# Two-layer gated cross-attention with ternary and mixture-of-experts feed-forward blocks

A Trainium2 kernel in raw Bass, and a series of changes to it. Each change is traced through the code, then its result is given.

The attention part runs one software-pipelined body per batch: two leading bodies, a hardware loop over batch pairs, and three trailing bodies switched by the flags `exp`, `mx_on`, `prep`, `vals` and `epi`. In each body TensorE walks 104 units: `qk(u)` fills one of three `scores` banks, ScalarE exponentiates it into one of four `probs` slots, and `values` consumes that slot three units later into one of two `pv` banks, so the last three units finish in the following body. Between these, 128 chunk matmuls write two rotating `rowmax` banks for the next batch, and VectorE reduces them to row maxima. The sync engine refills the key and query halves of the current parity for the batch two ahead once `half_done` allows it. Inside this block the engines are ordered by counting semaphores, which the bodies lower again by fixed amounts.

## The inputs

The reference program's inputs, by name, type and shape:

~~~text
x: float32 [16, 256, 128]
ctx_1024: float32 [16, 1601, 128]
mask_BxS2_bf1: bool [16, 1601]
mask_Bx1xSxS2_ik1: int32 [16, 1, 256, 1601]
g_xattn: float32 [2]
g_ffn: float32 [2]
L0_xattn_Wq: float32 [128, 128]
L0_xattn_bq: float32 [128]
L0_xattn_Wk: float32 [128, 128]
L0_xattn_bk: float32 [128]
L0_xattn_Wv: float32 [128, 128]
L0_xattn_bv: float32 [128]
L0_xattn_Wo: float32 [128, 128]
L0_xattn_bo: float32 [128]
L0_ffn_W_fc: float32 [512, 128]
L0_ffn_ln_w: float32 [512]
L0_ffn_ln_b: float32 [512]
L0_ffn_W_proj: float32 [128, 512]
L1_xattn_Wq: float32 [128, 128]
L1_xattn_Wk: float32 [128, 128]
L1_xattn_Wv: float32 [128, 128]
L1_xattn_Wo: float32 [128, 128]
L1_xattn_bo: float32 [128]
L1_ffn_router_w: float32 [128, 8]
L1_ffn_w1: float32 [8, 128, 256]
L1_ffn_w3: float32 [8, 128, 256]
L1_ffn_w2: float32 [8, 256, 128]
~~~

## The kernel

This version passes the check below. Parts that the changes do not touch are left out, as marked.

~~~python
from contextlib import ExitStack
import concourse.bass as bass
from concourse import mybir
from concourse.alu_op_type import AluOpType as ALU
B, S, D = 16, 256, 128
S2 = 1601
H, DH = 16, 8
P = 128
QT = S // P
KT = -(-S2 // P)
S2P = KT * P
NT = B * QT
FF = 512
NE, FE = 8, 256
HP = H // 2
K_PARTS = (0, 1, 0, 1, 2, 0)
Q_PARTS = (0, 0, 1, 1, 0, 2)
NPROD = len(K_PARTS)
ROWS_OF_HEADS = 2 * DH
MAX_ROW = NPROD * ROWS_OF_HEADS
BIAS_ROW = MAX_ROW + 6
SCALE = float(DH) ** -0.5
LN_EPS = 1e-5
GAMMA_EPS = 1e-6
MASKED = -(2.0 ** 100)
PADDED = -(2.0 ** 120)
F32 = mybir.dt.float32
BF16 = mybir.dt.bfloat16
I32 = mybir.dt.int32
U8 = mybir.dt.uint8
ACT = mybir.ActivationFunctionType
AX = mybir.AxisListType
GROUPS = HP // 2
UNITS = GROUPS * KT * 2
HALF = UNITS // 2
KW = (401, 400, 400, 400)
KO = (0, 401, 801, 1201)
CHUNKS = HP * 2 * QT * 4
LAG = 3
NSB = 3
NPB = 4
NRB = 2
def chunk_slot(n):
    return n * 101 // CHUNKS
def chunks_at(u):
    return [n for n in range(CHUNKS) if chunk_slot(n) == u]
def unit(u):
    g, r = divmod(u, 2 * KT)
    return g, r // 2, 2 * g + r % 2, r % 2
AT_EPI = (6, 9)
AT_MAX_B = 12
AT_EPI_T = 18
AT_EPI_W = 21
AT_XN = 25
AT_Q = 28
AT_KP = (31, 34, 37, 40)
AT_MAX_A = 54
AT_V = (60, 63, 66, 69)
AT_MASK = (72, 76, 80, 84)
AT_Q_HI, AT_Q_MID = 30, 36
AT_K_HI, AT_K_MID = 44, 56
VT = ((0, 4), (4, 8), (8, 12), (12, 13))
def layer_norm_stats(nc, block, x, bn, mv, ve, rstd, minus_half, ve_ready, rstd_ready, x_in=None):
    def on_vector(dve):
        if x_in is not None:
            dve.wait_ge(x_in, 16)
        for t in range(NT):
# ... lines 68 to 71 left out
        dve.drain()
        nc.vector.tensor_scalar(ve[:], mv[:, :, 1], LN_EPS, None, ALU.add).then_inc(ve_ready, 1)
        dve.wait_ge(rstd_ready, 1)
    def on_gpsimd(pool):
        nc.gpsimd.memset(minus_half[:], -0.5)
        pool.drain()
        pool.wait_ge(ve_ready, 1)
        nc.gpsimd.tensor_tensor(rstd[:], ve[:], minus_half[:], ALU.pow).then_inc(rstd_ready, 1)
    return on_vector, on_gpsimd
def attention(nc, layer, x, stats, ident, ident_bf, head_of, row_of, d, scratch):
    first = layer == 0
    with ExitStack() as ctx:
        def sb(name, shape, dt):
            return ctx.enter_context(nc.sbuf_tensor(f"a{layer}_{name}", shape, dt))
        def pb(name, shape, dt=F32):
            return ctx.enter_context(nc.psum_tensor(f"a{layer}_{name}", shape, dt))
        def sem(name):
            return ctx.enter_context(nc.semaphore(f"a{layer}_{name}"))
        bn, mv, ve, rstd, minus_half = stats
        kx = sb("kx", [P, 2, HP, S2P], BF16)
        qx = sb("qx", [P, 2, HP, 2, S], BF16)
        vx = sb("vx", [P, 2, KT, H, DH + 1], F32)
        ctxT = sb("ctxT", [P, 2, S2], F32)
        kf = sb("kf", [P, S2], F32)
# ... lines 96 to 99 left out
        qparts = sb("qparts", [P, 3, 2, S], BF16)
        probs = sb("probs", [P, NPB, 2 * S], F32)
        outT = sb("outT", [P, GROUPS, S], F32)
        attn = sb("attn", [P, QT, D], F32)
        attnT = sb("attnT", [P, S], F32)
# ... lines 105 to 122 left out
        if first:
# ... lines 124 to 127 left out
            bias = sb("bias", [B + 1, S2P], BF16)
        else:
            mask_in = sb("mask_in", [P, QT, S2], I32)
            mbias = sb("mbias", [P, 2, QT, S2], BF16)
            mbiasT = sb("mbiasT", [P, 2, KT, S], BF16)
            masked = sb("masked", [P, 2, KW[0]], BF16)
        rowmax = [pb(f"rowmax{i}", [P, 512]) for i in range(NRB)]
        scores = [pb(f"scores{i}", [P, 512]) for i in range(NSB)]
        pv = [pb(f"pv{i}", [P, 512]) for i in range(2)]
        shared = pb("shared", [P, 512])
        shared_bf = shared[:, :].bitcast(BF16)
        loaded = sem("loaded")
        x_in = sem("x_in")
        zeroed = sem("zeroed")
        zeros_kept = sem("zeros_kept")
        bias_ready = sem("bias_ready")
        ready = sem("ready")
        ve_ready, rstd_ready = sem("ve_ready"), sem("rstd_ready")
        scores_ready = sem("scores_ready")
        probs_ready = sem("probs_ready")
        probs_used = sem("probs_used")
        tail_ready = sem("tail_ready")
        tail_used = sem("tail_used")
        rowmax_ready = sem("rowmax_ready")
        rowmax_read = sem("rowmax_read")
        shared_act = sem("shared_act")
        shared_dve = sem("shared_dve")
        shared_read = sem("shared_read")
        group_copied = sem("group_copied")
        half_done = sem("half_done")
        parts_in = [sem("parts_in0"), sem("parts_in1")]
        ctx_in = [sem("ctx_in0"), sem("ctx_in1")]
        mask_landed = sem("mask_landed")
        mbias_ready = sem("mbias_ready")
        mbias_free = sem("mbias_free")
        kf_ready = sem("kf_ready")
        km_ready = sem("km_ready")
        khi_ready = sem("khi_ready")
        kr_ready = sem("kr_ready")
        kmid_ready = sem("kmid_ready")
        ksplit = sem("ksplit")
# ... lines 169 to 178 left out
        NPARTS_DMA = 16 * (2 * NPROD + 2)
        with nc.Block() as block:
            stats_dve, stats_pool = layer_norm_stats(nc, block, x, bn, mv, ve, rstd, minus_half,
                                                     ve_ready, rstd_ready, x_in if first else None)
            @block.sync
            def _(sp):
                n = 0
                if first:
                    sp.dma_start(x[:, QT:, :], d["x"].rearrange("b (t p) c -> p (b t) c", p=P)).then_inc(x_in, 16)
                    sp.dma_start(all_keep[:, :], d["keep"]).then_inc(loaded, 16)
                    sp.dma_start(bv[:, :], d["bv"].partition_broadcast(P)).then_inc(loaded, 16)
                    sp.dma_start(bq[:, :], d["bq"]).then_inc(loaded, 16)
                    sp.dma_start(bk[:, :], d["bk"]).then_inc(loaded, 16)
                    n = 4
                for w, name in ((wq, "wq"), (wk, "wk"), (wv, "wv"), (wo, "wo")):
                    sp.dma_start(w[:, :], d[name]).then_inc(loaded, 16)
                sp.dma_start(bo[:, :], d["bo"].partition_broadcast(P)).then_inc(loaded, 16)
                sp.dma_start(gate[:, :], d["gate"].partition_broadcast(P)).then_inc(loaded, 16)
                sp.wait_ge(loaded, 16 * (n + 6))
                sp.wait_ge(zeroed, 1)
                for par in range(2):
                    sp.dma_start(qscr[par, 3].rearrange("p c q -> (p c) q"), qparts[:, 0].rearrange("p j q -> p (j q)"))\
                      .then_inc(zeros_kept, 16)
                if first:
                    sp.wait_ge(bias_ready, 1)
                    sp.dma_start(bscr, bias[:, :]).then_inc(zeros_kept, 16)
                    sp.dma_start(keepscr, ones_kept[:, :]).then_inc(zeros_kept, 16)
                    sp.wait_ge(zeros_kept, 64)
                else:
                    sp.wait_ge(zeros_kept, 32)
            @block.vector
            def _(dve):
                nc.vector.memset(kx[:], 0.0)
                nc.vector.memset(pv[0][:], 0.0)
                nc.vector.memset(pv[1][:], 0.0)
                nc.vector.memset(probs[:], 1.0)
                nc.vector.memset(outT[:], 1.0)
                dve.drain()
                nc.vector.memset(qparts[:], 0.0).then_inc(zeroed, 1)
                if first:
                    nc.vector.memset(bias[:], 0.0)
                    dve.drain()
                    nc.vector.memset(bias[:, S2:S2P], PADDED)
                    dve.wait_ge(loaded, 16 * 10)
                    nc.vector.tensor_copy(ones_kept[:, :], all_keep[:, :])
                    nc.vector.tensor_scalar(bias[0:B, 0:S2], all_keep[:, :], -1.0, -MASKED,
                                            ALU.add, ALU.mult)
                    dve.drain()
                    nc.vector.tensor_scalar(bq2[:, :], head_of[:, :], bq[:, 0:1], None, ALU.mult)\
                        .then_inc(bias_ready, 1)
                else:
                    nc.vector.memset(bk[:], 0.0)
                    nc.vector.memset(bq2[:], 0.0)
                stats_dve(dve)
            @block.scalar
            def _(act):
                act.wait_ge(loaded, 16 * (10 if first else 6))
                nc.scalar.activation(tgate[:, :], gate[:, :], ACT.Tanh)
            @block.gpsimd
            def _(pool):
                nc.gpsimd.memset(qx[:], 0.0)
                nc.gpsimd.memset(vx[:], 0.0)
                if not first:
                    nc.gpsimd.memset(mbiasT[:], 0.0)
                pool.drain()
                nc.gpsimd.memset(vx[:, :, 0:KT - 1, :, DH:DH + 1], 1.0)
                pool.drain()
                nc.gpsimd.memset(vx[0:S2 - (KT - 1) * P, :, KT - 1, :, DH:DH + 1], 1.0)
                pool.drain()
                nc.gpsimd.memset(qx[MAX_ROW:BIAS_ROW + 1], 1.0)
                pool.drain()
                nc.gpsimd.memset(qx[MAX_ROW:BIAS_ROW], 0.0)
                pool.wait_ge(zeroed, 1)
                pool.drain()
                nc.gpsimd.memset(kx[MAX_ROW:BIAS_ROW], 1.0)
                pool.drain()
                stats_pool(pool)
        def pe_body(par, exp, mx_on, prep, vals, epi):
            nxt = 1 - par
            rounds = [0]
            def shared_free():
                if rounds[0]:
                    pe.wait_ge(shared_read, rounds[0])
                rounds[0] += 1
            def qk(u):
                g, t, p, _ = unit(u)
                out = scores[u % NSB][:, :]
                mm = nc.tensor.matmul(out, kx[:, par, p, t * P:(t + 1) * P], qx[:, par, p, :, :],
                                      start=True, stop=first)
                if not first:
                    mm = nc.tensor.matmul(out, ident_bf[:, :],
                                          mbiasT[:, par, t:t + 1, :].broadcast_to([P, 2, S]),
                                          start=False, stop=True)
                mm.then_inc(scores_ready, 1)
            def values(u, of=par):
                g, t, p, a = unit(u)
                if t == 0 and a == 0:
                    if g == 0:
                        pe.wait_ge(group_copied, GROUPS - 1)
                    if g >= 2:
                        pe.wait_ge(group_copied, g - 1)
                for j in range(2):
                    row = 32 * (2 * a + j)
                    mm = nc.tensor.matmul(pv[g % 2][row:row + DH + 1, 0:S], vx[:, of, t, 2 * p + j, :],
                                          probs[:, u % NPB, j * S:(j + 1) * S],
                                          start=(t == 0), stop=(t == KT - 1), skip_group_check=True)
                    if j == 0 and u in (HALF - LAG + 1, UNITS - LAG - 1):
                        mm.then_inc(half_done, 1)
                mm.then_inc(probs_used if u < UNITS - LAG else tail_used, 1)
            def chunk(n):
                p, j, qt, c = n // 16, n // 8 % 2, n // 4 % 2, n % 4
                if n == 0:
                    pe.wait_ge(parts_in[0], NPARTS_DMA)
                    pe.sem_inc(parts_in[0], -NPARTS_DMA)
                if n == CHUNKS // 2:
                    pe.wait_ge(parts_in[1], NPARTS_DMA)
                    pe.sem_inc(parts_in[1], -NPARTS_DMA)
                if n >= NRB:
                    pe.wait_ge(rowmax_read, n - NRB + 1)
                nc.tensor.matmul(rowmax[n % NRB][:, 0:KW[c]], qx[:, nxt, p, j, qt * P:(qt + 1) * P],
                                 kx[:, nxt, p, KO[c]:KO[c] + KW[c]], start=True, stop=True)\
                    .then_inc(rowmax_ready, 1)
                if not exp and n in (1, CHUNKS // 2 + 1):
                    pe.drain().then_inc(half_done, 1)
            def put_maxima(par_of, half, waits):
                pe.wait_ge(nparts_ready, waits)
                shared_free()
                for p in range(HP // 2):
                    for qt in range(QT):
                        o = (p * QT + qt) * P
                        mm = nc.tensor.transpose(shared_bf[0:6, o:o + P],
                                                 nparts[:, qt, p, :, :], ident_bf[:, :])
                mm.then_inc(shared_act, 1)
            nmax = [0]
            for u in range(UNITS):
                if epi and u < LAG:
                    pe.wait_ge(tail_ready, min(u + 2, LAG))
                    if u == LAG - 1:
                        pe.sem_inc(tail_ready, -LAG)
                if exp and u >= LAG:
                    pe.wait_ge(probs_ready, u - LAG + 1)
                if exp:
                    qk(u)
                if mx_on:
                    for n in chunks_at(u):
                        chunk(n)
                if epi and u < LAG:
                    values(UNITS - LAG + u, nxt)
                if exp and u >= LAG:
                    values(u - LAG)
                if epi and u == AT_EPI[0]:
                    pe.wait_ge(group_copied, GROUPS)
                    pe.sem_inc(group_copied, -GROUPS)
                if epi and u in AT_EPI:
                    qt = AT_EPI.index(u)
                    shared_free()
                    for g in range(GROUPS):
                        mm = nc.tensor.transpose(shared[:, g * P:(g + 1) * P],
                                                 outT[:, g, qt * P:(qt + 1) * P], ident[:, :])
                    mm.then_inc(shared_dve, 1)
                if exp and u == AT_MAX_B:
                    nmax[0] += 1
                    put_maxima(par, 1, nmax[0])
                if epi and u == AT_EPI_T:
                    pe.wait_ge(attn_ready, 1)
                    shared_free()
                    for qt in range(QT):
                        mm = nc.tensor.transpose(shared[:, qt * P:(qt + 1) * P], attn[:, qt, :], ident[:, :])
                    mm.then_inc(shared_act, 1)
                if epi and u == AT_EPI_W:
                    shared_free()
                    for qt in range(QT):
                        mm = nc.tensor.matmul(shared[:, qt * P:(qt + 1) * P],
                                              attnT[:, qt * P:(qt + 1) * P], wo[:, :], start=True, stop=True)
                    mm.then_inc(shared_dve, 1)
                if prep and u == AT_XN:
                    pe.wait_ge(xn_ready, 1)
                    shared_free()
                    for qt in range(QT):
                        mm = nc.tensor.transpose(shared[:, qt * P:(qt + 1) * P], xn[:, qt, :], ident[:, :])
                    mm.then_inc(shared_act, 1)
                if prep and u == AT_Q:
                    shared_free()
                    nc.tensor.matmul(shared[:, 0:S], wq[:, :], xnT[:, :], start=True, stop=True)\
                        .then_inc(shared_act, 1)
                if prep and u in AT_KP:
# ... lines 365 to 369 left out
                    nc.tensor.matmul(shared[:, 0:KW[i]], wk[:, :], ctxT[:, par, KO[i]:KO[i] + KW[i]],
                                     start=True, stop=True).then_inc(shared_act, 1)
                if mx_on and u == AT_MAX_A:
                    nmax[0] += 1
                    put_maxima(nxt, 0, nmax[0])
                if vals and u in AT_V:
                    shared_free()
                    for t in range(*VT[AT_V.index(u)]):
                        w = min(P, S2 - t * P)
                        o = t % 4 * P
                        mm = nc.tensor.matmul(shared[0:w, o:o + D], ctxT[:, nxt, t * P:t * P + w],
                                              wv[:, :], start=True, stop=True)
                    mm.then_inc(shared_act, 1)
                if vals and not first and u in AT_MASK:
                    shared_free()
                    for t in range(*VT[AT_MASK.index(u)]):
                        w = min(P, S2 - t * P)
                        for qt in range(QT):
                            o = (t % 4 * QT + qt) * P
                            mm = nc.tensor.transpose(shared_bf[0:w, o:o + P],
                                                     mbias[:, nxt, qt, t * P:t * P + w], ident_bf[:, :])
                    mm.then_inc(shared_act, 1)
            if mx_on and not exp:
                pe.drain().then_inc(half_done, 1)
            if exp:
                pe.sem_inc(probs_ready, -(UNITS - LAG))
            if mx_on:
                pe.wait_ge(rowmax_read, CHUNKS)
                pe.sem_inc(rowmax_read, -CHUNKS)
            if rounds[0]:
                pe.wait_ge(shared_read, rounds[0])
                pe.sem_inc(shared_read, -rounds[0])
            if nmax[0]:
                pe.sem_inc(nparts_ready, -nmax[0])
            if epi:
                pe.sem_inc(attn_ready, -1)
            if prep:
                pe.sem_inc(xn_ready, -1)
        def act_body(par, exp, mx_on, prep, vals, epi):
            nxt = 1 - par
            rounds = [0]
            def shared_full():
                rounds[0] += 1
                act.wait_ge(shared_act, rounds[0])
            def put_maxima(par_of, half, i):
                if i == 0:
                    shared_full()
                j, pp = i // 2, i % 2
                ins = nc.scalar.activation(
                    qx[MAX_ROW:BIAS_ROW, par_of, 4 * half + 2 * pp:4 * half + 2 * pp + 2, j, :],
                    shared_bf[0:6, 512 * pp:512 * (pp + 1)].rearrange("r (p q) -> r p q", q=S), ACT.Copy,
                    scale=row_of[0:6, j:j + 1])
                if i == 3:
                    ins.then_inc(shared_read, 1)
            def group(g):
                if g < GROUPS - 1:
                    act.wait_ge(probs_used, 2 * KT * (g + 1))
                else:
                    act.wait_ge(tail_used, LAG)
                    act.sem_inc(tail_used, -LAG)
                nc.scalar.copy(outT[:, g, :], pv[g % 2][:, 0:S]).then_inc(group_copied, 1)
            if epi:
                act.wait_ge(probs_used, UNITS - LAG)
                act.sem_inc(probs_used, -(UNITS - LAG))
            for u in range(UNITS):
                if exp:
                    act.wait_ge(scores_ready, u + 1)
                    if u >= NPB:
                        act.wait_ge(probs_used, u - NPB + 1)
                    elif epi and u:
                        act.wait_ge(tail_used, u)
                    nc.scalar.activation(probs[:, u % NPB, :], scores[u % NSB][:, :], ACT.Exp, scale=SCALE)\
                        .then_inc(probs_ready if u < UNITS - LAG else tail_ready, 1)
                if epi and u == NPB - 1:
                    group(GROUPS - 1)
                if exp and u > LAG + 1 and (u - LAG - 1) % (2 * KT) == 2 * KT - 1:
                    group((u - LAG - 1) // (2 * KT))
                if exp and AT_MAX_B <= u < AT_MAX_B + 4:
                    put_maxima(par, 1, u - AT_MAX_B)
                if epi and u == AT_EPI_T:
                    shared_full()
                    nc.scalar.copy(attnT[:, :], shared[:, 0:S]).then_inc(shared_read, 1)
                if prep and u == AT_XN:
                    shared_full()
                    nc.scalar.copy(xnT[:, :], shared[:, 0:S]).then_inc(shared_read, 1)
                if prep and u == AT_Q:
                    shared_full()
                    for j in range(2):
                        ins = nc.scalar.activation(qf[:, j, :], shared[:, 0:S], ACT.Identity,
                                                   scale=head_of[:, j:j + 1], bias=bq2[:, j:j + 1])
                    ins.then_inc(shared_read, 1)
                if prep and u == AT_Q_HI:
                    act.wait_ge(parts_free, 1)
                    act.sem_inc(parts_free, -1)
# ... lines 464 to 484 left out
                if prep and AT_K_MID <= u < AT_K_MID + 4:
# ... lines 486 to 490 left out
                    if i == 3:
                        ins.then_inc(kmid_ready, 1)
                if mx_on and AT_MAX_A <= u < AT_MAX_A + 4:
                    put_maxima(nxt, 0, u - AT_MAX_A)
                if vals and u in AT_V:
                    a, b = VT[AT_V.index(u)]
                    w = min(P, S2 - a * P)
                    shared_full()
                    nc.scalar.copy(vx[0:w, nxt, a:b, :, 0:DH],
                                   shared[0:w, 0:(b - a) * D].rearrange("k (t h e) -> k t h e", h=H, e=DH))\
                        .then_inc(shared_read, 1)
                if vals and not first and u in AT_MASK:
                    a, b = VT[AT_MASK.index(u)]
                    w = min(P, S2 - a * P)
                    shared_full()
                    nc.scalar.copy(mbiasT[0:w, nxt, a:b, :],
                                   shared_bf[0:w, 0:(b - a) * S].rearrange("k (t q) -> k t q", q=S))\
                        .then_inc(shared_read, 1)
            if exp:
                act.sem_inc(scores_ready, -UNITS)
            if rounds[0]:
                act.sem_inc(shared_act, -rounds[0])
        def dve_body(par, exp, mx_on, prep, vals, epi, b):
            nxt = 1 - par
            rounds = [0]
            def shared_full():
                rounds[0] += 1
                dve.wait_ge(shared_dve, rounds[0])
            def split_maxima(half):
                dve.drain()
                nc.vector.tensor_reduce(nm[:], mx[:, :, 4 * half:4 * half + 4, :, :], AX.X, ALU.max, negate=True)
                dve.drain()
                nc.vector.tensor_copy(nparts[:, :, :, :, 0], nm[:])
# ... lines 524 to 528 left out
                nc.vector.tensor_tensor(nparts[:, :, :, :, 2], nr[:], nparts[:, :, :, :, 1], ALU.subtract)\
                    .then_inc(nparts_ready, 1)
            if exp:
                split_maxima(1)
            for u in range(UNITS):
                if mx_on:
                    for n in chunks_at(u):
                        p, j, qt, c = n // 16, n // 8 % 2, n // 4 % 2, n % 4
                        dve.wait_ge(rowmax_ready, n + 1)
                        src, dst = rowmax[n % NRB][:, 0:KW[c]], mx[:, qt, p, j, c:c + 1]
                        if first:
                            nc.vector.tensor_reduce(dst, src, AX.X, ALU.max).then_inc(rowmax_read, 1)
                        else:
                            if n == 0:
                                dve.wait_ge(mbias_ready, 1)
                                dve.sem_inc(mbias_ready, -1)
                            nc.vector.tensor_tensor_reduce(masked[:, n % 2, 0:KW[c]], src,
                                                           mbias[:, nxt, qt, KO[c]:KO[c] + KW[c]], 1.0, PADDED, ALU.add, ALU.max, dst)\
                                .then_inc(rowmax_read, 1)
                    if CHUNKS // 2 - 1 in chunks_at(u):
                        split_maxima(0)
                if epi and u in AT_EPI:
                    qt = AT_EPI.index(u)
                    shared_full()
# ... lines 553 to 560 left out
                    if first:
                        ins = nc.vector.tensor_tensor(attn[:, qt, :], attn[:, qt, :], bv[:, :], ALU.add)
                        if qt == 1:
                            ins.then_inc(attn_ready, 1)
                    elif qt == 1:
                        dve.drain().then_inc(attn_ready, 1)
                if epi and u == AT_EPI_W:
                    shared_full()
                    nc.vector.tensor_tensor(step[:], shared[:, 0:S].rearrange("q (t c) -> q t c", t=QT),
# ... lines 570 to 583 left out
            if rounds[0]:
                dve.sem_inc(shared_dve, -rounds[0])
            if mx_on:
                dve.sem_inc(rowmax_ready, -CHUNKS)
                if not first:
                    dve.drain().then_inc(mbias_free, 1)
        def pool_body(par, exp, mx_on, prep, vals, epi):
            if not prep:
                return
            if not first:
                pool.wait_ge(mask_landed, 16)
# ... lines 595 to 621 left out
            nc.gpsimd.tensor_tensor(kparts[:, 2, :], kr[:, :], kparts[:, 1, :], ALU.subtract).then_inc(ksplit, 1)
        def sp_body(par, exp, mx_on, prep, vals, epi, b):
            if prep:
                sp.dma_start(ctxT[:, par, :], d["ctxT"][bass.ds(b + 2, 1)].rearrange("a p k -> p (a k)"))\
                    .then_inc(ctx_in[par], 16)
                if first:
                    sp.dma_start(keep[:, :], keepscr[bass.ds(b + 2, 1), :].broadcast_to([P, S2]))\
                        .then_inc(mask_landed, 16)
                else:
                    sp.dma_start(mask_in[:, :, :], d["mask"][bass.ds(b + 2, 1)]
                                 .rearrange("a (t p) k -> p (a t) k", p=P)).then_inc(mask_landed, 16)
# ... lines 633 to 642 left out
            for half in range(2):
                if exp or mx_on:
                    sp.wait_ge(half_done, half + 1)
                if prep:
# ... lines 647 to 654 left out
                    sp.dma_start(qx[MAX_ROW:BIAS_ROW, par, ps].rearrange("c p j q -> c p (j q)"),
                                 qscr[par, 3, ps, 0:6].rearrange("p c q -> c p q")).then_inc(parts_in[half], 16)
                    row = bass.ds(b + 2, 1) if first else slice(B, B + 1)
                    sp.dma_start(kx[BIAS_ROW:BIAS_ROW + 1, par, ps, :],
                                 bscr[row, :].unsqueeze(1).broadcast_to([1, 4, S2P]))\
                        .then_inc(parts_in[half], 16)
            if exp:
                sp.sem_inc(half_done, -2)
            elif mx_on:
                sp.wait_ge(half_done, 3)
                sp.sem_inc(half_done, -3)
        pe = act = dve = pool = sp = None
        before = [(-2, dict(exp=0, mx_on=0, prep=1, vals=0, epi=0)),
                  (-1, dict(exp=0, mx_on=1, prep=1, vals=1, epi=0))]
        steady = dict(exp=1, mx_on=1, prep=1, vals=1, epi=1)
        after = [(B - 2, dict(exp=1, mx_on=1, prep=0, vals=1, epi=1)),
                 (B - 1, dict(exp=1, mx_on=0, prep=0, vals=0, epi=1)),
                 (B, dict(exp=0, mx_on=0, prep=0, vals=0, epi=1))]
        def whole(eng, body, with_batch):
            def one(b, par, flags):
                if with_batch:
                    body(par, b=b, **flags)
                else:
                    body(par, **flags)
            for b, flags in before:
                one(b, b % 2, flags)
            with eng.Fori(0, (B - 2) // 2) as i:
                for par in range(2):
                    one(i * 2 + par, par, steady)
            for b, flags in after:
                one(b, b % 2, flags)
        with nc.Block() as block:
            @block.tensor
            def _(eng):
                nonlocal pe
                pe = eng
                pe.sem_inc(probs_used, UNITS - LAG)
                whole(eng, pe_body, False)
            @block.scalar
            def _(eng):
                nonlocal act
                act = eng
                act.sem_inc(tail_ready, LAG)
                act.sem_inc(group_copied, GROUPS - 1)
                whole(eng, act_body, False)
            @block.vector
            def _(eng):
                nonlocal dve
                dve = eng
                whole(eng, dve_body, True)
            @block.gpsimd
            def _(eng):
                nonlocal pool
                pool = eng
                pool.sem_inc(mbias_free, 2)
                whole(eng, pool_body, False)
            @block.sync
            def _(eng):
                nonlocal sp
                sp = eng
                sp.sem_inc(parts_free, 1)
                whole(eng, sp_body, True)
                sp.drain()
def ternary_ffn(nc, x, stats, ident, d):
    FC = FF // P
    LANES = 4
    with ExitStack() as ctx:
        def sb(name, shape, dt=F32):
            return ctx.enter_context(nc.sbuf_tensor(f"f0_{name}", shape, dt))
        def sem(name):
            return ctx.enter_context(nc.semaphore(f"f0_{name}"))
# ... lines 726 to 747 left out
        pa = [ctx.enter_context(nc.psum_tensor(f"f0_pa{i}", [P, 512], F32)) for i in range(LANES)]
        pb = [ctx.enter_context(nc.psum_tensor(f"f0_pb{i}", [P, 512], F32)) for i in range(LANES)]
# ... lines 750 to 764 left out
        with nc.Block() as block:
# ... lines 766 to 768 left out
            def _(sp):
                sp.dma_start(w[0][:, :], d["w_fcT"]).then_inc(loaded, 16)
                sp.dma_start(w[1][:, :, :], d["w_projT"].rearrange("(c p) d -> p c d", p=P)).then_inc(loaded, 16)
                sp.dma_start(lw[:, :], d["ln_w"]).then_inc(loaded, 16)
                sp.dma_start(lb[:, :], d["ln_b"]).then_inc(loaded, 16)
                sp.dma_start(gate[:, :], d["gate"].partition_broadcast(P)).then_inc(loaded, 16)
            @block.tensor
            def _(pe):
                pe.wait_ge(mag_ready, 1)
                nc.tensor.matmul(pa[0][:, 0:2], ones[:, :], part[:, :], start=True, stop=True)\
                    .then_inc(sums_ready, 1)
                pe.wait_ge(w_ready, 1)
                with pe.Fori(0, NT // LANES):
                    for i in range(LANES):
                        pe.wait_ge(xn_ready, i + 1)
                        nc.tensor.transpose(pa[i][:, 0:P], xn[:, i, :], ident[:, :]).then_inc(xnT_ready, 1)
                    for i in range(LANES):
                        pe.wait_ge(xnT_copied, i + 1)
                        nc.tensor.matmul(pb[i][:, :], xnT[:, i, :], w[0][:, :], start=True, stop=True)\
                            .then_inc(fc_ready, 1)
                    for i in range(LANES):
                        pe.wait_ge(hn_ready, i + 1)
                        for c in range(FC):
                            mm = nc.tensor.transpose(pa[i][:, c * P:(c + 1) * P],
                                                     hn[:, i, c * P:(c + 1) * P], ident[:, :])
                        mm.then_inc(hT_ready, 1)
                    for i in range(LANES):
                        pe.wait_ge(hT_copied, i + 1)
                        for c in range(FC):
                            mm = nc.tensor.matmul(pb[i][:, 0:D], hT[:, i, c, :], w[1][:, c, :],
                                                  start=(c == 0), stop=(c == FC - 1))
                        mm.then_inc(proj_ready, 1)
                    pe.wait_ge(proj_read, LANES)
                    for s in (xn_ready, xnT_copied, hn_ready, hT_copied, proj_read):
                        pe.sem_inc(s, -LANES)
            @block.scalar
            def _(act):
                act.wait_ge(loaded, 80)
                nc.scalar.activation(tgate[:, :], gate[:, :], ACT.Tanh)
                with act.Fori(0, NT // LANES):
                    for i in range(LANES):
                        act.wait_ge(xnT_ready, i + 1)
                        nc.scalar.copy(xnT[:, i, :], pa[i][:, 0:P]).then_inc(xnT_copied, 1)
                    for i in range(LANES):
                        act.wait_ge(fc_ready, i + 1)
                        nc.scalar.activation(h[:, i, :], pb[i][:, :], ACT.Gelu).then_inc(gelu_ready, 1)
                    for i in range(LANES):
                        act.wait_ge(hT_ready, i + 1)
                        for c in range(FC):
                            ins = nc.scalar.activation(hT[:, i, c, :], pa[i][:, c * P:(c + 1) * P], ACT.Identity,
                                                       scale=lw[:, c:c + 1], bias=lb[:, c:c + 1])
                        ins.then_inc(hT_copied, 1)
                    for s in (xnT_ready, fc_ready, hT_ready):
                        act.sem_inc(s, -LANES)
            @block.gpsimd
            def _(pool):
                stats_pool(pool)
                with pool.Fori(0, NT // LANES):
                    for i in range(LANES):
                        pool.wait_ge(hve_ready, i + 1)
                        nc.gpsimd.tensor_tensor(hrs[:, i:i + 1], hve[:, i:i + 1], minus_half[:, i:i + 1], ALU.pow)\
                            .then_inc(hrs_ready, 1)
                    pool.sem_inc(hve_ready, -LANES)
# ... lines 832 to 836 left out
            def _(dve):
# ... lines 838 to 855 left out
                with dve.Fori(0, NT // LANES) as n:
# ... lines 857 to 861 left out
                    for i in range(LANES):
# ... lines 863 to 866 left out
                        dve.drain()
                        nc.vector.tensor_scalar(hve[:, i:i + 1], hmv[:, i, 1:2], LN_EPS, None, ALU.add)\
                            .then_inc(hve_ready, 1)
                        if i:
# ... lines 871 to 879 left out
def expert_ffn(nc, x, stats, ident, d, out):
    TT = 4
    T = TT * P
    NG = NT // TT
    FC = FE // P
    with ExitStack() as ctx:
        def sb(name, shape, dt=F32):
            return ctx.enter_context(nc.sbuf_tensor(f"f1_{name}", shape, dt))
        def pb(name):
            return ctx.enter_context(nc.psum_tensor(f"f1_{name}", [P, 512], F32))
        def sem(name):
            return ctx.enter_context(nc.semaphore(f"f1_{name}"))
# ... lines 892 to 937 left out
        NC = NE * FC
        with nc.Block() as block:
# ... lines 940 to 942 left out
            def _(sp):
                sp.dma_start(router[:, :], d["router"]).then_inc(loaded, 16)
                sp.dma_start(below[:, :, :], d["below"].partition_broadcast(P)).then_inc(loaded, 16)
                sp.dma_start(gate[:, :], d["gate"].partition_broadcast(P)).then_inc(loaded, 16)
                sp.dma_start(w1[:, :, :], d["w1"].rearrange("e h f -> h e f")).then_inc(loaded, 16)
                sp.dma_start(w3[:, :, :], d["w3"].rearrange("e h f -> h e f")).then_inc(loaded, 16)
                sp.dma_start(w2[:, :, :, :], d["w2"].rearrange("e (c p) h -> p e c h", p=P)).then_inc(loaded, 16)
                out_v = out.rearrange("b (t p) c -> p (b t) c", p=P)
                with sp.Fori(0, NG // 2) as n:
                    for k in range(2):
                        sp.wait_ge(res_ready, k + 1)
                        sp.dma_start(out_v[:, bass.ds((n * 2 + k) * TT, TT), :], res[:, k]).then_inc(stored[k], 16)
                    for k in range(2):
                        sp.wait_ge(stored[k], 16)
                        sp.sem_inc(stored[k], -16)
                        sp.sem_inc(res_free, 1)
                    sp.sem_inc(res_ready, -2)
            @block.tensor
            def _(pe):
                pe.wait_ge(loaded, 96)
                with pe.Fori(0, NG):
                    pe.wait_ge(xn_ready, 1)
                    for i in range(TT):
                        mm = nc.tensor.transpose(pt[:, i * P:(i + 1) * P], xn[:, i, :], ident[:, :])
                    mm.then_inc(xnT_ready, 1)
                    pe.wait_ge(xnT_copied, 1)
                    for i in range(TT):
                        mm = nc.tensor.matmul(pt[:, i * NE:(i + 1) * NE], xnT[:, i * P:(i + 1) * P], router[:, :],
                                              start=True, stop=True)
                    mm.then_inc(logits_ready, 1)
                    for e in range(NE + 1):
                        for c in range(FC if e < NE else 0):
# ... lines 975 to 981 left out
                        if e > 0:
# ... lines 983 to 986 left out
                            for i in range(TT):
                                for c in range(FC):
                                    mm = nc.tensor.matmul(po[f % 2][:, i * P:(i + 1) * P],
                                                          hT[:, (f * FC + c) % 4, i * P:(i + 1) * P],
                                                          w2[:, f, c, :], start=(c == 0), stop=(c == FC - 1))
                            mm.then_inc(expert_ready, 1)
                    pe.wait_ge(expert_read, NE)
                    pe.sem_inc(xn_ready, -1)
# ... lines 995 to 998 left out
            def _(act):
                act.wait_ge(loaded, 96)
                nc.scalar.activation(tgate[:, :], gate[:, :], ACT.Tanh)
                with act.Fori(0, NG):
                    act.wait_ge(xnT_ready, 1)
                    nc.scalar.copy(xnT[:, :], pt[:, :]).then_inc(xnT_copied, 1)
                    for k in range(NC):
                        act.wait_ge(gates_ready, k + 1)
                        if k >= 2:
                            act.wait_ge(sg_used, k - 1)
                        nc.scalar.activation(sg[:, k % 2, :], pg[k % 2][:, :], ACT.Silu).then_inc(silu_ready, 1)
                        if k == 1:
                            act.wait_ge(lead_ready, 1)
                            nc.scalar.activation(th[:, :, :], lead[:, :, :], ACT.Tanh, scale=0.5).then_inc(th_ready, 1)
                    act.wait_ge(sg_used, NC)
                    act.sem_inc(xnT_ready, -1)
                    act.sem_inc(gates_ready, -NC)
                    act.sem_inc(lead_ready, -1)
                    act.sem_inc(sg_used, -NC)
            @block.gpsimd
            def _(pool):
                stats_pool(pool)
# ... lines 1021 to 1088 left out
            def _(dve):
                dve.wait_ge(loaded, 96)
                stats_dve(dve)
                dve.sem_inc(res_free, 2)
                with dve.Fori(0, NG // 2) as n:
                    for half in range(2):
                        tiles(dve, n * 2 + half, half)
                    dve.sem_inc(res_free, -2)
def flamingo(nc, d, out):
    with ExitStack() as ctx:
        def sb(name, shape, dt=F32):
            return ctx.enter_context(nc.sbuf_tensor(name, shape, dt))
# ... lines 1101 to 1107 left out
        kscr = nc.dram_tensor("key_parts", [2, 3, HP, 2 * DH, S2], BF16, kind="Internal").ap()
        qscr = nc.dram_tensor("query_parts", [2, 4, HP, 2 * DH, 2 * S], BF16, kind="Internal").ap()
        bscr = nc.dram_tensor("key_bias", [B + 1, S2P], BF16, kind="Internal").ap()
        keepscr = nc.dram_tensor("key_mask", [B, S2], BF16, kind="Internal").ap()
        consts_in = ctx.enter_context(nc.semaphore("consts_in"))
        with nc.Block() as block:
            @block.sync
            def _(sp):
                sp.dma_start(ident[:, :], d["ident"]).then_inc(consts_in, 16)
                sp.dma_start(head_of[:, :], d["head_of"]).then_inc(consts_in, 16)
                sp.dma_start(row_of[:, :], d["row_of"]).then_inc(consts_in, 16)
                sp.wait_ge(consts_in, 48)
            @block.vector
            def _(dve):
                nc.vector.memset(x[:, 0:QT, :], 0.0)
                dve.wait_ge(consts_in, 48)
                nc.vector.tensor_copy(ident_bf[:, :], ident[:, :])
# ... lines 1125 to 1138 left out
def kernel(**inputs):
# ... lines 1140 to 1165 left out
    for name, v in layout.items():
        v = np.ascontiguousarray(v)
        arrays[f"in_{name}"] = v
        d[name] = nc.dram_tensor(f"in_{name}", v.shape, mybir.dt.from_np(v.dtype), kind="ExternalInput").ap()
    out = nc.dram_tensor("out_x", (B, S, D), F32, kind="ExternalOutput").ap()
# ... lines 1171 to 1174 left out
~~~

## The check

Each version is built for the chip and then run in the instruction-level simulator with its race detector on. The run must end, and the outputs must be finite and agree with the reference within bounds. A version can fail by a data race (a PSUM bank conflict among them), a semaphore race, a deadlock, NaN or inf, wrong values, a read of memory that it has not written, or a refusal by the build. The simulator fills memory that was never written with NaN and refuses most reads of bytes that still belong to an earlier tile.

## Change 1, to the kernel above

~~~diff
--- before.py
+++ after.py
@@ -40,10 +40,9 @@
 NSB = 3
 NPB = 4
 NRB = 2
-def chunk_slot(n):
-    return n * 101 // CHUNKS
-def chunks_at(u):
-    return [n for n in range(CHUNKS) if chunk_slot(n) == u]
+def chunks_at(u, after=None):
+    return [n for n in range(CHUNKS) if n * 203 // CHUNKS // 2 == u
+            and after in (None, n * 203 // CHUNKS % 2)]
 def unit(u):
     g, r = divmod(u, 2 * KT)
     return g, r // 2, 2 * g + r % 2, r % 2
@@ -326,6 +325,9 @@
                     values(UNITS - LAG + u, nxt)
                 if exp and u >= LAG:
                     values(u - LAG)
+                if mx_on:
+                    for n in chunks_at(u, 1):
+                        chunk(n)
                 if epi and u == AT_EPI[0]:
                     pe.wait_ge(group_copied, GROUPS)
                     pe.sem_inc(group_copied, -GROUPS)
~~~

The change replaces chunk_slot with a half-slot formula inside chunks_at, gives it an optional after argument, and adds a second chunk loop after values in pe_body while the first loop stays as written. Two things are to be checked: whether pe_body issues each chunk n exactly once per batch, and whether rowmax_ready, rowmax_read and parts_in receive the counts that their waits and subtractions assume.

The half slot of chunk n is `n * 203 // CHUNKS` with `CHUNKS` = 128, which gives 0 for n = 0 and 1 for n = 1, both in unit 0. The loop before `values` still calls `chunks_at(u)` with `after` None, so at u = 0 it issues chunks 0 and 1. The added loop calls `chunks_at(u, 1)`, which selects odd half slots, and at u = 0 that is chunk 1. Chunk 1 is issued twice.

In the body of batch -1 the first chunk 1 raises `rowmax_ready` to 2. `dve_body` waits for n + 1 = 2 and reduces `rowmax[1]`. The second chunk 1 skips the wait under `if n >= NRB`, since 1 is below 2, and with `exp` and `epi` both 0 no `values` call stands between. Its matmul writes `rowmax[1]` on all 128 partitions with nothing ordering it against that reduction: TensorE and VectorE meet in one PSUM bank.

A second fault waits at u = 50: chunk 64 has half slot 101, so `parts_in[1]` is awaited and lowered by 224 twice. Unit 0 comes first.

Verdict: it fails with a data race.

Result: the version failed with a data race.

~~~text
PsumBankConflict: PSUM bank conflict (core 0): DVE READ(a0_rowmax1) and the earlier PE WRITE(a0_rowmax1) both use PSUM bank 1, partitions 0-31, and nothing orders them: the earlier instruction is PE instruction #10 and engine DVE is only synchronized with PE instructions through #9. Two engines may not access one 2048-byte PSUM bank within the same 32-partition quadrant at the same time, reads included and whether or not their bytes overlap (here partitions 0-127 on PE and 0-127 on DVE): the bank is one single-ported RAM per partition and the hardware does not arbitrate. On trn2 the NEFF runs to completion and NRT reports TRAINIUM_NC_ERROR_TYPE_PSUM_COLLISION (NRT_EXEC_COMPLETED_WITH_ERR, code 1004), a colliding read can return corrupted data and a colliding Activation or DVE write is mostly dropped; measured for every pairing of a PE write, an Activation read or write and a DVE read or write in one block, clean across quadrants and across banks. Order the two with a semaphore wait, or put them on different banks. (neuron-cc's scheduler fences such pairs, in a pass concourse does not run; Tile serializes the accesses to each PSUM bank.)
[cut]
~~~

## Change 2, to the kernel above

~~~diff
--- before.py
+++ after.py
@@ -146,8 +146,6 @@
         scores_ready = sem("scores_ready")
         probs_ready = sem("probs_ready")
         probs_used = sem("probs_used")
-        tail_ready = sem("tail_ready")
-        tail_used = sem("tail_used")
         rowmax_ready = sem("rowmax_ready")
         rowmax_read = sem("rowmax_read")
         shared_act = sem("shared_act")
@@ -282,9 +280,9 @@
                     mm = nc.tensor.matmul(pv[g % 2][row:row + DH + 1, 0:S], vx[:, of, t, 2 * p + j, :],
                                           probs[:, u % NPB, j * S:(j + 1) * S],
                                           start=(t == 0), stop=(t == KT - 1), skip_group_check=True)
-                    if j == 0 and u in (HALF - LAG + 1, UNITS - LAG - 1):
+                    if j == 0 and u in (HALF - LAG + 1, UNITS - LAG + 1):
                         mm.then_inc(half_done, 1)
-                mm.then_inc(probs_used if u < UNITS - LAG else tail_used, 1)
+                mm.then_inc(probs_used, 1)
             def chunk(n):
                 p, j, qt, c = n // 16, n // 8 % 2, n // 4 % 2, n % 4
                 if n == 0:
@@ -312,9 +310,9 @@
             nmax = [0]
             for u in range(UNITS):
                 if epi and u < LAG:
-                    pe.wait_ge(tail_ready, min(u + 2, LAG))
-                    if u == LAG - 1:
-                        pe.sem_inc(tail_ready, -LAG)
+                    pe.wait_ge(probs_ready, UNITS - LAG + 1 + max(u, min(u + 1, LAG - 1)))
+                if u == LAG and epi:
+                    pe.sem_inc(probs_ready, -UNITS)
                 if exp and u >= LAG:
                     pe.wait_ge(probs_ready, u - LAG + 1)
                 if exp:
@@ -391,8 +389,6 @@
                     mm.then_inc(shared_act, 1)
             if mx_on and not exp:
                 pe.drain().then_inc(half_done, 1)
-            if exp:
-                pe.sem_inc(probs_ready, -(UNITS - LAG))
             if mx_on:
                 pe.wait_ge(rowmax_read, CHUNKS)
                 pe.sem_inc(rowmax_read, -CHUNKS)
@@ -422,26 +418,20 @@
                 if i == 3:
                     ins.then_inc(shared_read, 1)
             def group(g):
-                if g < GROUPS - 1:
-                    act.wait_ge(probs_used, 2 * KT * (g + 1))
-                else:
-                    act.wait_ge(tail_used, LAG)
-                    act.sem_inc(tail_used, -LAG)
+                act.wait_ge(probs_used, 2 * KT * (g + 1))
                 nc.scalar.copy(outT[:, g, :], pv[g % 2][:, 0:S]).then_inc(group_copied, 1)
-            if epi:
-                act.wait_ge(probs_used, UNITS - LAG)
-                act.sem_inc(probs_used, -(UNITS - LAG))
             for u in range(UNITS):
                 if exp:
                     act.wait_ge(scores_ready, u + 1)
                     if u >= NPB:
                         act.wait_ge(probs_used, u - NPB + 1)
-                    elif epi and u:
-                        act.wait_ge(tail_used, u)
+                    elif epi:
+                        act.wait_ge(probs_used, UNITS - NPB + 1 + u)
                     nc.scalar.activation(probs[:, u % NPB, :], scores[u % NSB][:, :], ACT.Exp, scale=SCALE)\
-                        .then_inc(probs_ready if u < UNITS - LAG else tail_ready, 1)
+                        .then_inc(probs_ready, 1)
                 if epi and u == NPB - 1:
                     group(GROUPS - 1)
+                    act.sem_inc(probs_used, -UNITS)
                 if exp and u > LAG + 1 and (u - LAG - 1) % (2 * KT) == 2 * KT - 1:
                     group((u - LAG - 1) // (2 * KT))
                 if exp and AT_MAX_B <= u < AT_MAX_B + 4:
@@ -694,7 +684,7 @@
             def _(eng):
                 nonlocal act
                 act = eng
-                act.sem_inc(tail_ready, LAG)
+                act.sem_inc(probs_ready, UNITS)
                 act.sem_inc(group_copied, GROUPS - 1)
                 whole(eng, act_body, False)
             @block.vector
~~~

The change folds tail_ready and tail_used into probs_ready and probs_used, subtracting UNITS early in the following batch, and ties the second half_done increment to values unit UNITS - LAG + 1. Two things are to be checked: whether every half_done count that sp_body accepts, from the first steady batch on, follows the last reads of the kx and qx half it overwrites, and whether the new thresholds protect each reused probs slot.

`values` now raises `half_done` at units `HALF - LAG + 1` = 50 and `UNITS - LAG + 1` = 102. A body calls `values(u - LAG)` for units 0 to 100 only. Unit 102 is called one body later, at u = 1, through `values(UNITS - LAG + u, nxt)`, and batch 0 makes that call too. After `sp_body` has subtracted batch -1's three increments, batch 0 therefore raises `half_done` to 1 at u = 1 and to 2 at u = 53, where `values(50)` stands.

`sp_body` takes 2 as leave to overwrite the second half of `kx[:, par]`. `qk(u)` reads that half, p from 4 to 7, for u from 52 to 103. The count places the copy behind `qk(53)`. Even the key split's last ScalarE step is at u = `AT_K_MID` + 3 = 59, so units 60 to 103 are read with nothing holding the copy back.

The `probs` thresholds do cover the slots: for u below 4 the wait is 101 + u, and slot u was last read by unit 100 + u. The key overwrite remains a race.

Verdict: it fails with a data race.

Result: the version failed with a data race.

~~~text
RaceCondition: Single-core race (core 0)
WRITE(a0_kx) without proper synchronization with prior op READ(a0_kx) which is PE instruction #456, but this WRITE is only synchronized with PE instructions through #451. The current op is SDMA packets on HWDGE queue of SP (qSPDynamicHW) engines 0,1,2,3,4,5,6,7,8,9,10,11,12,13,14,15 (#99 on engine 0).
Prior Instruction I-1011 :  PE Matmult wait:S[a0_probs_ready]>=58 out=[dt.float32@a0_scores0_set:[[512, 128], [1, 512]]] in=[dt.bfloat16@a0_qx_set+2048:[[8192, 128], [1, 512]], dt.bfloat16@a0_kx_set+7168:[[26624, 128], [1, 128]]] start_tensor_calc=True stop_tensor_calc=True tile_size=(128, 128) tile_position=(0, 0)  update:S[a0_scores_ready]++1
[cut]
~~~

## Change 3, to the kernel above

~~~diff
--- before.py
+++ after.py
@@ -40,10 +40,9 @@
 NSB = 3
 NPB = 4
 NRB = 2
-def chunk_slot(n):
-    return n * 101 // CHUNKS
-def chunks_at(u):
-    return [n for n in range(CHUNKS) if chunk_slot(n) == u]
+def chunks_at(u, after=None):
+    return [n for n in range(CHUNKS) if n * 203 // CHUNKS // 2 == u
+            and after in (None, n * 203 // CHUNKS % 2)]
 def unit(u):
     g, r = divmod(u, 2 * KT)
     return g, r // 2, 2 * g + r % 2, r % 2
~~~

The change removes chunk_slot and gives chunks_at a formula in half slots, n * 203 // CHUNKS // 2, with an optional after argument that no caller passes. Two things are to be checked: whether every chunk n falls in exactly one u below UNITS, in ascending order for both pe_body and dve_body, and whether split_maxima(0) still comes before the wait on nparts_ready at AT_MAX_A.

With `CHUNKS` = 128, `n * 203 // CHUNKS // 2` is the floor of 203n / 256. It never falls as n grows; chunk 0 lands in unit 0 and chunk 127 in 25781 / 256, unit 100, below `UNITS` = 104. With `after` None the second condition is always true. So each chunk has exactly one unit, and `pe_body` and `dve_body`, both walking `range(CHUNKS)` inside each unit, meet them as 0, 1, up to 127. From n = 2 on, chunk n rewrites `rowmax[n % NRB]` only after `rowmax_read` reaches n - 1, when chunk n - 2 has been reduced, and 128 increments meet subtractions of `CHUNKS`.

Chunk 63 falls in 12789 / 256, unit 49. `dve_body` calls `split_maxima(0)` there, after `rowmax_ready` has reached 64 and, where `epi` is set, after the `shared_dve` rounds of units 6, 9 and 21. TensorE issues all of that by its own unit 49. Its wait on `nparts_ready` stands at `AT_MAX_A` = 54, and chunk 66, the first needing a reduction made after `split_maxima(0)`, needs only VectorE's own progress past chunk 64, which TensorE has already issued. No circle closes.

Verdict: it passes the check.

Result: the version passed the check.

## Change 4, on top of change 3

~~~diff
--- before.py
+++ after.py
@@ -319,12 +319,15 @@
                 if exp:
                     qk(u)
                 if mx_on:
-                    for n in chunks_at(u):
+                    for n in chunks_at(u, 0):
                         chunk(n)
                 if epi and u < LAG:
                     values(UNITS - LAG + u, nxt)
                 if exp and u >= LAG:
                     values(u - LAG)
+                if mx_on:
+                    for n in chunks_at(u, 1):
+                        chunk(n)
                 if epi and u == AT_EPI[0]:
                     pe.wait_ge(group_copied, GROUPS)
                     pe.sem_inc(group_copied, -GROUPS)
~~~

The change splits the chunks of each unit in pe_body, issuing those of the first half slot before values and those of the second after it. Two things are to be checked: whether the two loops together issue every chunk once and in the order dve_body consumes them through rowmax_ready, and whether the waits in values and in the later chunks form no cycle with act_body or dve_body.

The half slot `n * 203 // CHUNKS` grows by 203 / 128 per chunk, more than one, so no two chunks share a half slot and a unit holds at most one even and one odd. The first loop takes `chunks_at(u, 0)`, the second `chunks_at(u, 1)`, and every parity is 0 or 1. Each chunk is issued once, and even before odd inside a unit is ascending n. `dve_body` walks `chunks_at(u)` in that same order, so `rowmax_ready` >= n + 1 still means chunk n is written.

The waits inside `values` are on `group_copied`. Unit 52, at u = 55, needs group 0, which ScalarE copies at its u = 29 after `values(25)`; unit 78, at u = 81, needs group 1, copied at u = 55 after `values(51)`. Unit 0 needs three copies from the preceding body or the preset. None depends on a chunk that TensorE issues after the wait.

A later chunk n waits for VectorE to read chunk n - 2, already issued. Chunk 63, half slot 99, is issued in unit 49, ahead of the `nparts_ready` wait at 54, and both loops precede the `AT_EPI` transposes that VectorE awaits after its chunks.

Verdict: it passes the check.

Result: the version passed the check.

## Change 5, to the kernel above

~~~diff
--- before.py
+++ after.py
@@ -422,15 +422,8 @@
                 if i == 3:
                     ins.then_inc(shared_read, 1)
             def group(g):
-                if g < GROUPS - 1:
-                    act.wait_ge(probs_used, 2 * KT * (g + 1))
-                else:
-                    act.wait_ge(tail_used, LAG)
-                    act.sem_inc(tail_used, -LAG)
+                act.wait_ge(probs_used, 2 * KT * (g + 1))
                 nc.scalar.copy(outT[:, g, :], pv[g % 2][:, 0:S]).then_inc(group_copied, 1)
-            if epi:
-                act.wait_ge(probs_used, UNITS - LAG)
-                act.sem_inc(probs_used, -(UNITS - LAG))
             for u in range(UNITS):
                 if exp:
                     act.wait_ge(scores_ready, u + 1)
~~~

The change makes group wait on probs_used for every g and removes from act_body the subtractions on tail_used and probs_used. Two things are to be checked: whether probs_used at each probs slot reuse counts only the values calls of the current batch, and whether the wait in group(GROUPS - 1) is reached exactly when the tail units have finished writing pv.

`probs_used` is preset to 101, and each batch adds 101 from units 0 to 100; nothing lowers it now. The wait `u - NPB + 1`, at most 100, therefore passes on old counts. The slots survive by another line: ScalarE's exponential of unit u waits for `scores_ready`, raised by `qk(u)`, and TensorE issues `values` on the slot's preceding unit before `qk(u)`. The Trainium skill's TensorE page states that matmuls complete in program order.

`group(GROUPS - 1)` runs at u = 3 of the following body, waits for `probs_used` >= 104 and copies `pv[1]`. With `exp` = 1 ScalarE has already waited for `qk(3)`, issued after `values(103)`. The last body, batch `B`, has `exp` = 0 and no such wait. There `probs_used` holds at least 101 + 15 * 101 = 1616, so 104 passes at once.

ScalarE's last tie to TensorE is then `qk(103)` of batch 15. `values(100)` follows it, and units 101 to 103 come in TensorE's own batch `B`; all four write `pv[1]`. The copy reads that bank with nothing ordering it behind those matmuls.

Verdict: it fails with a data race.

Result: the version failed with a data race.

~~~text
PsumBankConflict: PSUM bank conflict (core 0): Activation READ(a0_pv1) and the earlier PE WRITE(a0_pv1) both use PSUM bank 6, partitions 0-31, and nothing orders them: the earlier instruction is PE instruction #7807 and engine Activation is only synchronized with PE instructions through #7806. Two engines may not access one 2048-byte PSUM bank within the same 32-partition quadrant at the same time, reads included and whether or not their bytes overlap (here partitions 0-8 on PE and 0-127 on Activation): the bank is one single-ported RAM per partition and the hardware does not arbitrate. On trn2 the NEFF runs to completion and NRT reports TRAINIUM_NC_ERROR_TYPE_PSUM_COLLISION (NRT_EXEC_COMPLETED_WITH_ERR, code 1004), a colliding read can return corrupted data and a colliding Activation or DVE write is mostly dropped; measured for every pairing of a PE write, an Activation read or write and a DVE read or write in one block, clean across quadrants and across banks. Order the two with a semaphore wait, or put them on different banks. (neuron-cc's scheduler fences such pairs, in a pass concourse does not run; Tile serializes the accesses to each PSUM bank.)
[cut]
~~~
